# A change to a kernel

A Trainium2 kernel in raw Bass. Each change is traced through the code before it is run; then its result is given, and at the end why.

## The inputs

From the reference program:

~~~python
kernel_name = 'mk_gnn_resnorm_d1_gnn_r32_2a2f4e'
_drawn_inputs = setup_inputs
def setup_inputs(seed: int=0):
    np.random.seed(seed)
    _w = jnp.asarray
    def _rec_inputs():
        import jax
        import jax.numpy as jnp
        _gk = jax.random.key(seed)
        x = -0.000202 + 1 * jax.random.normal(jax.random.fold_in(_gk, 1), (50000, 64), jnp.float32)
        _s = jax.random.randint(jax.random.fold_in(_gk, 2), (25000,), 0, 50000, jnp.int32)
        _d = jax.random.randint(jax.random.fold_in(_gk, 3), (25000,), 0, 50000, jnp.int32)
        _loop = jnp.arange(50000, dtype=jnp.int32)
        src = jnp.concatenate([_s, _d, _loop])
        dst = jnp.concatenate([_d, _s, _loop])
        _o = jnp.argsort(dst, stable=True)
        src = src[_o]
        dst = dst[_o]
        return (x, src, dst)
    x, src, dst = _rec_inputs()
    def _L0_gnn_setup():
        import jax, jax.numpy as jnp
        import numpy as np
        N_NODES = 3125
        N_EDGES = 50000
        D = 64
        def _ngcf_conv(x, W1, W2, src, dst, n_nodes):
            ones = jnp.ones(src.shape[0], dtype=x.dtype)
            deg_out = jnp.clip(jax.ops.segment_sum(ones, src, num_segments=n_nodes), 1.0)
            deg_in = jnp.clip(jax.ops.segment_sum(ones, dst, num_segments=n_nodes), 1.0)
            norm = jax.lax.rsqrt(deg_out[src] * deg_in[dst])
            h_src = x[src]
            h_dst = x[dst]
            msg = (h_src @ W1 + h_src * h_dst @ W2) * norm[:, None]
            agg = jax.ops.segment_sum(msg, dst, num_segments=n_nodes)
            return x @ W1 + agg
        key = jax.random.key(seed)
        ks = jax.random.split(key, 8)
        s = 1.0 / np.sqrt(D)
        return {'x': jax.random.normal(ks[0], (N_NODES, D), dtype=jnp.float32), 'edge_src': jax.random.randint(ks[1], (N_EDGES,), 0, N_NODES, dtype=jnp.int32), 'edge_dst': jax.random.randint(ks[2], (N_EDGES,), 0, N_NODES, dtype=jnp.int32), 'W1_1': jax.random.normal(ks[3], (D, D), dtype=jnp.float32) * s, 'W2_1': jax.random.normal(ks[4], (D, D), dtype=jnp.float32) * s, 'W1_2': jax.random.normal(ks[5], (D, D), dtype=jnp.float32) * s, 'W2_2': jax.random.normal(ks[6], (D, D), dtype=jnp.float32) * s}
    _L0_gnn_all = _L0_gnn_setup()
    _L0_gnn_in = {k: v for k, v in _L0_gnn_all.items() if k in ('W1_1', 'W2_1', 'W1_2', 'W2_2')}
    del _L0_gnn_all
    return {'x': x, 'src': src, 'dst': dst, 'L0_gnn_W1_1': _L0_gnn_in['W1_1'], 'L0_gnn_W2_1': _L0_gnn_in['W2_1'], 'L0_gnn_W1_2': _L0_gnn_in['W1_2'], 'L0_gnn_W2_2': _L0_gnn_in['W2_2']}
def setup_inputs(seed=0):
    import zlib
    import numpy as np
    out = dict(_drawn_inputs(seed))
    spreads = {}
    factors = {}
    for name, (base, spread) in spreads.items():
        noise = np.random.default_rng([zlib.crc32(name.encode()), seed]).standard_normal(out[name].shape)
        drawn = base * np.exp(spread * noise) if base else spread * noise
        out[name] = jnp.asarray(drawn.astype(out[name].dtype))
    for name, factor in factors.items():
        out[name] = (out[name] * factor).astype(out[name].dtype)
    return out
~~~

## The kernel

This version passes the check below. Parts that the changes do not touch are left out, as marked.

~~~python
from contextlib import ExitStack
import numpy as np
import concourse.bass as bass
from concourse import mybir
P = 128
N_NODES, D, N_EDGES = 50000, 64, 100000
EPS = 1e-5
F32 = mybir.dt.float32
I32 = mybir.dt.int32
F16 = mybir.dt.float16
BF16 = mybir.dt.bfloat16
ALU = mybir.AluOpType
ACT = mybir.ActivationFunctionType
AX = mybir.AxisListType
TILES = 392
FULL_TILES = N_NODES // P
LAST_ROWS = N_NODES - FULL_TILES * P
ROW = D + 1
# ... lines 19 to 21 left out
CHUNKS = 398
LOW = 1024
def band(c):
    return range(max(0, (P * c - REACH) // CAP + 1), min(TILES - 1, (P * c + P - 1) // CAP) + 1)
RUN = 8 * P
EB = RUN // P
EP = -(-N_EDGES // RUN)
RAWS = EP * EB
LAST_RUN = N_EDGES - (EP - 1) * RUN
FULL_RUNS = 96
NO_EDGE = 65536
# ... lines 33 to 47 stand in the diff
X_LOADS = [(a, a + 33) for a in range(0, X_FIRST, 33)] + [(a, min(a + 42, FULL_TILES)) for a in range(X_FIRST, FULL_TILES, 42)]
assert EP == sum(FRAME_PS) and EP == FULL_RUNS + 2 and X_LOADS[-1][1] == FULL_TILES
def top(a):
    return a.bitcast(BF16).rearrange("p (d two) -> p d two", two=2)[:, :, 1]
def tops(a):
    return top(a.rearrange("p c d -> p (c d)")).rearrange("p (c d) -> p c d", d=D)
def prepare(nc, x, src, dst, tables, keepers):
    k = keepers
    with ExitStack() as ctx:
        def sb(name, shape, dt=F32):
            return ctx.enter_context(nc.sbuf_tensor("a_" + name, shape, dt))
        def sem(name):
            return ctx.enter_context(nc.semaphore("a_" + name))
        flat = k.xh[:, :, :].rearrange("p t d -> p (t d)")
        at = [X_FIRST * ROW]
        def scratch(width=RUN, dt=F32):
            a = flat[0:EP, at[0]:at[0] + width]
            at[0] += width
            return a if dt is F32 else a.bitcast(dt)
        d_i, s_i, num = scratch(RUN + 2, I32), scratch(RUN, I32), scratch()
        kb, tile_i, ahead, base = scratch(), scratch(RUN, I32), scratch(), scratch()
        is_self, step_up, drop_i, shifted_i = scratch(), scratch(), scratch(RUN, I32), scratch(RUN, I32)
        target_i, slane_i, low_i, number = scratch(RUN, I32), scratch(RUN, I32), scratch(RUN, I32), scratch()
        lane_i, col_i, stile_i, node_f = tile_i, num.bitcast(I32), drop_i, number
        lane, col, stile, slane, low, number_h = (scratch(RUN // 2, F16) for _ in range(6))
        assert at[0] <= FULL_TILES * ROW
# ... lines 74 to 89 stand in the diff
        built, consts, zero_out = sem("built"), sem("consts"), sem("zero_out")
        made, kept_made, float_made, shifted_made, number_made = (sem(n) for n in ("made", "kept_made", "float_made", "shifted_made", "number_made"))
# ... lines 92 to 97 stand in the diff
        tail_made, table_out = sem("tail_made"), sem("table_out")
        x_in = [sem(f"x_in{i}") for i in range(len(X_LOADS) + 1)]
        block = ctx.enter_context(nc.Block())
        x_full = x[0:FULL_TILES * P, :].rearrange("(t p) d -> p t d", p=P)
        table = tables[0][1:1 + P * TILES, :].rearrange("(p t) d -> p (t d)", p=P)
# ... lines 103 to 113 stand in the diff
            sp.dma_start(d_i[0:FULL_RUNS, 0:RUN + 1], rows).then_inc(dst_in, 16)
            sp.wait_ge(padded, 1)
            sp.dma_start(d_i[FULL_RUNS:FULL_RUNS + 1, 0:RUN + 1], dst[FULL_RUNS * RUN:(FULL_RUNS + 1) * RUN + 1].unsqueeze(0)).then_inc(dst_in, 16)
            sp.dma_start(d_i[EP - 1:EP, 0:LAST_RUN], dst[(EP - 1) * RUN:N_EDGES].unsqueeze(0)).then_inc(dst_in, 16)
            def load(i):
                a, b = X_LOADS[i]
                sp.dma_start(k.xh[:, a:b, 0:D], x_full[:, a:b, :]).then_inc(x_in[i], 16)
            early = sum(b <= X_FIRST for _, b in X_LOADS)
# ... lines 122 to 134 left out
            for n, (a, b) in enumerate(NORM_TILES):
                sp.wait_ge(norm_made, n + 1)
                for i, (first, last) in enumerate(X_LOADS):
                    if a < last and first < b:
                        sp.wait_ge(x_in[i], 16)
                if b == TILES:
# ... lines 141 to 144 left out
            sp.wait_ge(table_out, 16 * len(NORM_TILES))
        @block.gpsimd
        def _(pool):
            G = nc.gpsimd
            free = dict(allow_small_or_imprecise_dtypes=True)
            G.iota(num, pattern=[[1, RUN]], base=0, channel_multiplier=RUN, **free).then_inc(built, 1)
            pool.wait_ge(built, 1)
            G.affine_select(out=num, in_=num, compare_op=ALU.is_ge, fill=float(NO_EDGE), base=N_EDGES - 1,
                            pattern=[[-1, RUN]], channel_multiplier=-RUN).then_inc(num_made, 1)
            G.memset(k.ident[:, :], 0.0).then_inc(built, 1)
            pool.wait_ge(built, 2)
            G.affine_select(out=k.ident[:, :], in_=k.ident[:, :], compare_op=ALU.not_equal, fill=1.0,
                            base=0, pattern=[[-1, P]], channel_multiplier=1).then_inc(built, 1)
            G.memset(step16[:, :], 0.0).then_inc(built, 1)
            G.memset(wrap16[:, :], 0.0).then_inc(built, 1)
            pool.wait_ge(built, 3)
            G.tensor_copy(ident16[:, :], k.ident[:, :]).then_inc(consts, 1)
# ... lines 162 to 168 stand in the diff
            pool.wait_ge(built, 6)
            G.tensor_scalar(number_h, number, float(LOW), 1.0 / 64, ALU.add, ALU.mult).then_inc(number_made, 1)
            G.iota(win_s[:, :, :], pattern=[[1, WIN + max(FRAME_SHIFT)], [0, FRAME_PS[0]]], base=-BACK, channel_multiplier=0, **free).then_inc(consts, 1)
            G.iota(win_n[:, :, :], pattern=[[1, WIN], [0, FRAME_PS[0]]], base=-BACK - SHIFT, channel_multiplier=0, **free).then_inc(consts, 1)
            G.affine_select(out=step16[:, :], in_=step16[:, :], compare_op=ALU.not_equal, fill=64.0,
                            base=0, pattern=[[-1, P]], channel_multiplier=1).then_inc(built, 1)
            pool.wait_ge(built, 7)
            G.affine_select(out=step16[:, :], in_=step16[:, :], compare_op=ALU.not_equal, fill=-64.0,
                            base=1, pattern=[[-1, P]], channel_multiplier=1).then_inc(consts, 1)
            G.affine_select(out=wrap16[:, :], in_=wrap16[:, :], compare_op=ALU.not_equal, fill=-64.0,
                            base=1 - P, pattern=[[P, P]], channel_multiplier=1).then_inc(consts, 1)
            for i in range(0, LOW + 4 * P, LOW):
# ... lines 181 to 186 stand in the diff
                for b in range(EB):
                    last = nc.tensor.transpose(half(a)[:, b * EP:(b + 1) * EP], ARRAYS[a][:, b * P:(b + 1) * P], ident16[0:EP, 0:EP])
                last.then_inc(turned, 1)
            pe.wait_ge(base_made, 1)
            pe.wait_ge(built, 3)
            nc.tensor.transpose(bank[6][0:1, 0:EP], base[:, RUN - 1:RUN], k.ident[0:EP, 0:EP]).then_inc(base_up, 1)
            pe.wait_ge(carry_made, 1)
            nc.tensor.matmul(bank[7][0:EP, 0:1], carry_row[0:1, 0:EP], k.ones[0:1, 0:1], start=True, stop=True).then_inc(carry_down, 1)
            pe.wait_ge(consts, 1)
            for a in range(5):
                pe.wait_ge(halves_made, a + 1)
                array(a)
# ... lines 199 to 238 stand in the diff
        def _(act):
            A = nc.scalar.activation
            rows = src[0:FULL_RUNS * RUN].rearrange("(p j) -> p j", j=RUN)
            act.dma_start(s_i[0:FULL_RUNS, :], rows).then_inc(src_in, 16)
            act.wait_ge(padded, 2)
            act.dma_start(s_i[FULL_RUNS:FULL_RUNS + 1, :], src[FULL_RUNS * RUN:(FULL_RUNS + 1) * RUN].unsqueeze(0)).then_inc(src_in, 16)
            act.dma_start(s_i[EP - 1:EP, 0:LAST_RUN], src[(EP - 1) * RUN:N_EDGES].unsqueeze(0)).then_inc(src_in, 16)
            def copy(a):
                act.wait_ge(turned, a + 1)
                A(COPIES[a][:, :], half(a)[:, 0:RAWS], ACT.Copy).then_inc(copied, 1)
            act.wait_ge(dst_in, 48)
            A(node_f, d_i[:, 0:RUN], ACT.Copy).then_inc(float_made, 1)
            act.wait_ge(ints_made, 1)
            A(lane, lane_i, ACT.Copy).then_inc(halves_made, 1)
# ... lines 253 to 258 stand in the diff
            A(slane, slane_i, ACT.Identity, bias=k.ones[0:EP, :]).then_inc(halves_made, 1)
            copy(2)
            act.wait_ge(ints_made, 5)
# ... lines 262 to 272 stand in the diff
            n = [0]
            def step(ins):
                n[0] += 1
                ins.then_inc(made, 1)
                dve.wait_ge(made, n[0])
            V.memset(d_i[FULL_RUNS:EP, LAST_RUN:RUN + 1], NO_EDGE).then_inc(padded, 1)
            V.memset(s_i[FULL_RUNS:EP, LAST_RUN:RUN], 0).then_inc(padded, 1)
# ... lines 280 to 285 stand in the diff
            V.memset(carry_row[:, :], 0.0)
            V.memset(zero[:, :], 0.0)
            V.memset(k.grid[:, :, :], 0.0)
            V.memset(node_grid[:, :], 0.0)
            step(V.memset(k.number16[:, 0:1], (LOW + 1) / 64))
            own, after = d_i[:, 0:RUN], d_i[:, 1:RUN + 1]
            dve.wait_ge(num_made, 1)
            dve.wait_ge(dst_in, 48)
            V.tensor_tensor(kb, num, own, ALU.subtract).then_inc(kept_made, 1)
            V.tensor_single_scalar(tile_i, own, 7, op=ALU.logical_shift_right).then_inc(kept_made, 1)
            dve.wait_ge(kept_made, 2)
            step(V.scalar_tensor_tensor(ahead, tile_i, float(CAP), kb, ALU.mult, ALU.subtract))
            V.tensor_tensor_scan(base, ahead, ahead, 0.0, ALU.max, ALU.max).then_inc(base_made, 1)
# ... lines 299 to 301 left out
            step(V.tensor_copy(base_row[:, :], bank[6][0:1, 0:EP]))
            V.tensor_tensor_scan(carry_row[:, 1:EP + 1], base_row[:, :], base_row[:, :], 0.0, ALU.max, ALU.max).then_inc(carry_made, 1)
            step(V.tensor_tensor(step_up, after, own, ALU.subtract))
            step(V.scalar_tensor_tensor(drop_i, step_up, 0.0, is_self, ALU.not_equal, ALU.mult))
            dve.wait_ge(carry_down, 1)
            step(V.tensor_copy(carry[:, :], bank[7][0:EP, 0:1]))
            step(V.scalar_tensor_tensor(target_i, base, carry[:, :], kb, ALU.max, ALU.add))
# ... lines 309 to 315 left out
            def hots(i):
                f, b0, nb = PIECES[i]
                if i >= 3:
                    dve.wait_ge(piece_placed, i - 2)
                w = FRAME_PS[f]
                V.tensor_tensor(hot[i % 3][:, :, 0:nb * w].rearrange("q l (b p) -> q l b p", b=nb), lanes[:, :, 0:w].unsqueeze(2).to_broadcast([P, P, nb, w]),
                                by_raw(lane_t, f, b0, nb).unsqueeze(1).to_broadcast([P, P, nb, w]), ALU.is_equal).then_inc(hots_made, 1)
            def spreads(f):
                w = FRAME_PS[f]
                shape = [P, WIN, EB, w]
# ... lines 326 to 351 stand in the diff
                dve.wait_ge(root_made, i + 1)
                step(V.reciprocal(r, r))
                step(V.tensor_tensor(q, r, r, ALU.mult))
                step(V.tensor_tensor(q, q, d, ALU.mult))
                step(V.tensor_scalar(q, q, -0.5, 1.5, ALU.mult, ALU.add))
                V.tensor_tensor(k.xh[:, a:b, D], r, q, ALU.mult).then_inc(norm_made, 1)
            def row_numbers(a, b):
                step(V.scalar_tensor_tensor(row_f[:, a:b], k.grid[:, 1, BACK + a:BACK + b], float(TILES), k.grid[:, 0, BACK + a:BACK + b], ALU.mult, ALU.add))
                step(V.tensor_scalar(row_f[:, a:b], row_f[:, a:b], float(-TILES), 0.0, ALU.add, ALU.max))
                V.tensor_single_scalar(k.row_i[:, a:b], row_f[:, a:b], float(P * TILES), op=ALU.min)
            V.tensor_reduce(k.extreme[0:EP, 1:2], step_up, AX.X, ALU.min).then_inc(checked, 1)
            step(V.scalar_tensor_tensor(is_self, base, carry[:, :], ahead, ALU.max, ALU.subtract))
            V.tensor_reduce(k.extreme[0:EP, 0:1], is_self, AX.X, ALU.max).then_inc(checked, 1)
            dve.wait_ge(copied, 1)
# ... lines 366 to 403 stand in the diff
BATCH = [8] * 49 + [4, 2]
FIRST = [sum(BATCH[:b]) for b in range(len(BATCH) + 1)]
BATCHES = len(BATCH)
GROUP = [(t, t + 8) for t in range(0, TILES - 8, 8)] + [(TILES - 8, TILES - 4), (TILES - 4, TILES)]
GROUPS = len(GROUP)
GN = 8
RING = 4
BANKS = 3
COUNT_AT = [{b: b for b in range(0, 44, 2)}, {b: b for b in range(1, 45, 2)}]
for l, late in enumerate(([44, 46], [45, 47, 48, 49, 50])):
    for i, b in enumerate(late):
# ... lines 415 to 417 left out
END_TILE = TILES - 24
# ... lines 419 to 424 left out
assert FIRST[-1] == CHUNKS
def batch_of(chunk):
    return max(b for b in range(BATCHES) if FIRST[b] <= chunk)
BEGINS = [CAP * a // P for a, _ in GROUP]
ENDS = [batch_of(min(CHUNKS - 1, (CAP * (b - 1) + REACH - 1) // P)) for _, b in GROUP]
GROUP_OF = [g for g, (a, b) in enumerate(GROUP) for _ in range(a, b)]
def ended(s):
    return [g for g in range(GROUPS) if ENDS[g] == s]
def layer(nc, l, x, out, tables, flag, keepers):
    k = keepers
    with ExitStack() as ctx:
        def sb(name, shape, dt=F32):
            return ctx.enter_context(nc.sbuf_tensor(f"c{l}_" + name, shape, dt))
        def sem(name):
            return ctx.enter_context(nc.semaphore(f"c{l}_" + name))
        def ps(name, shape):
            return ctx.enter_context(nc.psum_tensor(f"c{l}_" + name, shape, F32))
# ... lines 442 to 444 left out
        hot_l, hot_t = sb("hot_l", [P, 8, P], F16), sb("hot_t", [P, 8, TILES], F16)
# ... lines 446 to 448 left out
        own_end = sb("own_end", [P, TILES - END_TILE, D])
        if l == 0:
# ... lines 451 to 453 left out
            filled, here, checks = sb("filled", [P, CHUNKS]), sb("here", [P, TILES]), sb("checks", [P, 2])
# ... lines 455 to 463 left out
        split, sel_made, summed, own_made, scaled_made, sums_made, uv_made, turned, uvt_made, multiplied = (sem(n) for n in (
            "split", "sel_made", "summed", "own_made", "scaled_made", "sums_made", "uv_made", "turned", "uvt_made", "multiplied"))
        rows_scaled, rest_made, y_made, step_made = (sem(n) for n in ("rows_scaled", "rest_made", "y_made", "step_made"))
        z_made, total_made, centred, squared, var_made, std_made, rstd_made = (sem(n) for n in (
            "z_made", "total_made", "centred", "squared", "var_made", "std_made", "rstd_made"))
        hidden_made, flat_made, high_made, rests_made, middle_made = (sem(n) for n in ("hidden_made", "flat_made", "high_made", "rests_made", "middle_made"))
        hots_made, counted, cleared = sem("hots_made"), sem("counted"), sem("cleared")
        tally_made, tallied = sem("tally_made"), sem("tallied")
        own_end_made, end_in, end_total, settled, w_made, last_made = (sem(n) for n in (
            "own_end_made", "end_in", "end_total", "settled", "w_made", "last_made"))
        gathered = [sem(f"gathered{j}") for j in range(RING)]
        stored, res_in = [sem(f"stored{j}") for j in range(4)], [sem(f"res_in{j}") for j in range(3)]
# ... lines 476 to 486 left out
        b0, b1, b2 = range(BATCHES - 3, BATCHES)
# ... lines 488 to 490 left out
        def done(eng, s, v):
            if v > 0:
                eng.wait_ge(s, v)
        def landed(eng, b):
            eng.wait_ge(gathered[b % RING], 16 * sum(BATCH[b % RING:b + 1:RING]))
        def wide(g):
            return GROUP[g][1] - GROUP[g][0]
# ... lines 498 to 502 left out
        def _(sp):
# ... lines 504 to 545 left out
        def _(pool):
# ... lines 547 to 553 left out
        def _(pe):
# ... lines 555 to 572 left out
            def count(b):
                pe.wait_ge(hots_made, COUNTS[l].index(b) + 1)
# ... lines 575 to 627 left out
        def _(act):
            A = nc.scalar.activation
# ... lines 630 to 640 left out
            def scale(g):
# ... lines 642 to 653 left out
            def relu(g):
                a, b = GROUP[g]
                w, bank = b - a, p_out[g % 2]
# ... lines 657 to 659 left out
                else:
                    act.wait_ge(multiplied, g + 1)
                    A(k.xh[:, a:b, 0:D], bank[:, 0:w, :], ACT.Relu).then_inc(hidden_made, 1)
# ... lines 663 to 669 left out
                A(three(y[:, g % 4, 0:w])[0], from_rows, ACT.Copy).then_inc(high_made, 1)
            def middle(g):
# ... lines 672 to 675 left out
                if g in END_GROUPS:
                    A(second, tops(flat_rest[:, g % 2, 0:w]), ACT.Copy).then_inc(middle_made, 1)
                    A(k.xh[:, a:b, 0:D], p_out[g % 2][:, 0:w, :], ACT.Relu).then_inc(hidden_made, 1)
                else:
                    A(second, p_out[g % 2][:, 0:w], ACT.Copy).then_inc(middle_made, 1)
            def square(g):
                act.wait_ge(centred, g + 1)
                done(act, var_made, g)
                A(sq[:, 0:wide(g)], z[:, g % 4, 0:wide(g)], ACT.Square).then_inc(squared, 1)
            def deviate(g):
                act.wait_ge(var_made, g + 1)
                A(std[:, g % 4], var[:, g % 4], ACT.Sqrt, bias=k.eps[:, :], scale=1.0 / D).then_inc(std_made, 1)
# ... lines 688 to 750 left out
        def _(dve):
# ... lines 752 to 765 left out
            def cut(b):
# ... lines 767 to 769 left out
                V.tensor_tensor(yr[:, j, 0:n], rows[:, b % RING, 0:n, 0:D], rows[:, b % RING, 0:n, D:ROW].to_broadcast([P, n, D]), ALU.mult).then_inc(rows_scaled, 1)
                dve.wait_ge(rows_scaled, b + 1)
                high = yr[:, j, 0:n].rearrange("p c d -> p (c d)")
                V.tensor_tensor(rest[:, j, 0:n].rearrange("p c d -> p (c d)"), high, top(high), ALU.subtract).then_inc(rest_made, 1)
                dve.wait_ge(rest_made, b + 1)
                low = rest[:, j, 0:n].rearrange("p c d -> p (c d)")
                V.tensor_tensor(lo[:, j, 0:n].rearrange("p c d -> p (c d)"), low, top(low), ALU.subtract).then_inc(split, 1)
            def rests(g):
                bank = p_out[g % 2][:, 0:wide(g)]
                dve.wait_ge(high_made, g + 1)
                V.tensor_tensor(bank, bank, three(y[:, g % 4, 0:wide(g)])[0], ALU.subtract).then_inc(rests_made, 1)
            def last_parts(g):
                first, second, third = three(y[:, g % 4, 0:wide(g)])
                dve.wait_ge(middle_made, g + 1)
                V.tensor_tensor(third, p_out[g % 2][:, 0:wide(g)], second, ALU.subtract).then_inc(y_made, 1)
            def hots(b):
                i = COUNTS[l].index(b)
                n, c = BATCH[b], FIRST[b]
                done(dve, counted, i)
                for m in range(n):
                    slot = slice(BACK + c + m, BACK + c + m + 1)
                    V.tensor_scalar(hot_l[:, m], k.place[:, 0:P], k.grid[:, 1, slot], None, ALU.is_equal)
                    last = V.tensor_scalar(hot_t[:, m], k.place[:, 0:TILES], k.grid[:, 0, slot], None, ALU.is_equal)
                last.then_inc(hots_made, 1)
            def join(g):
                w, bank = wide(g), p_sum[g % BANKS]
# ... lines 796 to 802 left out
                V.tensor_tensor(bank[:, 0:w], bank[:, 0:w], own_rows, ALU.add).then_inc(sums_made, 1)
            def norms(g):
                a, b = GROUP[g]
                return k.xh[:, a:b, D:ROW].to_broadcast([P, b - a, D])
            def scale(g):
                bank = p_sum[g % BANKS][:, 0:wide(g)]
                dve.wait_ge(sums_made, g + 1)
                V.tensor_tensor(bank, bank, norms(g), ALU.mult).then_inc(scaled_made, 1)
            def end_rows(g):
# ... lines 812 to 815 left out
                V.scalar_tensor_tensor(flat[:, j, 0:w], p_out[j][:, 0:w], 0.0, norms(g), ALU.max, ALU.mult).then_inc(flat_made, 1)
                dve.wait_ge(flat_made, g + 1)
                done(dve, middle_made, g - 1)
                V.tensor_tensor(flat_rest[:, j, 0:w], flat[:, j, 0:w], tops(flat[:, j, 0:w]), ALU.subtract).then_inc(rests_made, 1)
                dve.wait_ge(rests_made, g + 1)
                done(dve, stored[g % 4], 16 * (g // 4))
                V.tensor_tensor(three(y[:, g % 4, 0:w])[2], flat_rest[:, j, 0:w], tops(flat_rest[:, j, 0:w]), ALU.subtract).then_inc(y_made, 1)
            def normalize(g):
# ... lines 824 to 826 left out
                V.tensor_tensor(y[:, g % 4, 0:w], z[:, j, 0:w], rstd[:, j, 0:w].unsqueeze(2).to_broadcast([P, w, D]), ALU.mult).then_inc(last_made, 1)
            def products(g):
                a, b = GROUP[g]
                w, j, bank = b - a, g % 2, p_sum[g % BANKS]
# ... lines 831 to 834 left out
                V.tensor_tensor(uv[:, j, 0:w, 1, :], bank[:, 0:w], h, ALU.mult).then_inc(uv_made, 1)
            def centre_weights():
                step(V.tensor_reduce(w_total[:, :], k.wcat[:, 1, :], AX.X, ALU.add))
                step(V.tensor_scalar(w_total[:, :], w_total[:, :], 1.0 / D, None, ALU.mult))
                V.tensor_scalar(w_centred[:, :], k.wcat[:, 1, :], w_total[:, :], None, ALU.subtract).then_inc(w_made, 1)
            def settle(i):
                a, t = res_end[:, 8 * i:8 * i + 8], total_end[:, 8 * i:8 * i + 8]
                dve.wait_ge(end_in, 32)
                V.tensor_reduce(t, a, AX.X, ALU.add).then_inc(end_total, 1)
                dve.wait_ge(end_total, i + 1)
                V.scalar_tensor_tensor(a, t.unsqueeze(2).to_broadcast([P, 8, D]), -1.0 / D, a, ALU.mult, ALU.add).then_inc(settled, 1)
            def centre_end(g):
# ... lines 847 to 849 left out
                V.tensor_tensor(z[:, g % 4, 0:wide(g)], at_end(res_end, g), p_out[g % 2][:, 0:wide(g)], ALU.add).then_inc(centred, 1)
            def centre(g):
# ... lines 852 to 855 left out
                bank = p_out[g % 2][:, 0:w]
                V.tensor_tensor(bank, res[:, r, 0:w], bank, ALU.add).then_inc(z_made, 1)
                dve.wait_ge(z_made, g + 1)
                V.tensor_reduce(total[:, j, 0:w], bank, AX.X, ALU.add).then_inc(total_made, 1)
                dve.wait_ge(total_made, g + 1)
                V.scalar_tensor_tensor(z[:, j, 0:w], total[:, j, 0:w].unsqueeze(2).to_broadcast([P, w, D]), -1.0 / D, bank,
                                       ALU.mult, ALU.add).then_inc(centred, 1)
            def vary(g):
                w, j = wide(g), g % 4
                dve.wait_ge(squared, g + 1)
                V.tensor_reduce(var[:, j, 0:w], sq[:, 0:w], AX.X, ALU.add).then_inc(var_made, 1)
# ... lines 867 to 877 left out
            def verdict():
# ... lines 879 to 883 left out
                V.tensor_reduce(k.tally[:, 3:4], differs[:, :], AX.X, ALU.add).then_inc(tally_made, 1)
# ... lines 885 to 982 left out
GP = 125
G_CHUNKS = N_EDGES // GP
G_TILES = N_NODES // GP
# ... lines 986 to 990 left out
def general_path(nc, x, src, dst, weights, out, dram, run_if):
    with ExitStack() as ctx:
        def sb(name, shape, dt=F32):
            return ctx.enter_context(nc.sbuf_tensor("g_" + name, shape, dt))
        def sem(name):
            return ctx.enter_context(nc.semaphore("g_" + name))
        ident, before = sb("ident", [GP, GP]), sb("before", [GP, GP])
# ... lines 998 to 1006 left out
        deg, root, norm, newton = (sb(n, [GP, 2, G_TILES]) for n in ("deg", "root", "norm", "newton"))
# ... lines 1008 to 1012 left out
        p_sum = ctx.enter_context(nc.psum_tensor("g_p_sum", [GP, 512], F32))
        p_turn = [ctx.enter_context(nc.psum_tensor(f"g_p_turn{h}", [P, 512], F32)) for h in range(2)]
        p_out = ctx.enter_context(nc.psum_tensor("g_p_out", [GP, 512], F32))
        made, consts, cleared, w_in = sem("made"), sem("consts"), sem("cleared"), sem("w_in")
        key_in, key_spread, key_turned, same_made = sem("key_in"), sem("key_spread"), sem("key_turned"), sem("same_made")
        gathered, summed, total_made, added = sem("gathered"), sem("summed"), sem("total_made"), sem("added")
        deg_in, deg_made, rooted = sem("deg_in"), sem("deg_made"), sem("rooted")
        group_in, sums_in, uv_made, turned, uvt_made = sem("group_in"), sem("sums_in"), sem("uv_made"), sem("turned"), sem("uvt_made")
        multiplied, act_made, centred, squared = sem("multiplied"), sem("act_made"), sem("centred"), sem("squared")
        var_made, std_made, group_made, group_out = sem("var_made"), sem("std_made"), sem("group_made"), sem("group_out")
        hidden_out = sem("hidden_out")
        block = ctx.enter_context(nc.Block())
        by_lane = "(p t) d -> p t d"
# ... lines 1026 to 1031 left out
        def _(sp):
            with run_if(sp):
# ... lines 1034 to 1036 left out
                def keys(n):
                    with sp.Fori(0, G_CHUNKS) as c:
                        sp.dma_start(key_i[:, :], PASSES[n][0][bass.ds(c * GP, GP)].unsqueeze(1)).then_inc(key_in, 16)
                        sp.dma_start(from_i[:, :], src[bass.ds(c * GP, GP)].unsqueeze(1)).then_inc(key_in, 16)
                        sp.wait_ge(added, 16 * c + 16 * (1 + n * G_CHUNKS))
# ... lines 1042 to 1045 left out
                sp.wait_ge(added, 16 * 2 * G_CHUNKS)
                for k in range(2):
                    sp.dma_start(deg[:, k, :], dram[f"g_deg{k}"][0:N_NODES, :].rearrange("(p t) one -> p (t one)", p=GP)).then_inc(deg_in, 16)
# ... lines 1049 to 1071 left out
        def _(pool):
            with run_if(pool):
# ... lines 1074 to 1078 left out
                nc.gpsimd.affine_select(out=ident[:, :], in_=ident[:, :], compare_op=ALU.not_equal, fill=1.0,
                                        base=0, pattern=[[-1, GP]], channel_multiplier=1).then_inc(consts, 1)
                nc.gpsimd.affine_select(out=before[:, :], in_=before[:, :], compare_op=ALU.is_gt, fill=0.0,
                                        base=0, pattern=[[-1, GP]], channel_multiplier=1).then_inc(consts, 1)
# ... lines 1083 to 1113 left out
        def _(pe):
# ... lines 1115 to 1143 left out
        def _(act):
# ... lines 1145 to 1159 left out
        def _(dve):
            with run_if(dve):
# ... lines 1162 to 1197 left out
                def spread(k, g):
# ... lines 1199 to 1248 left out
        k.place = keep("place", [P, LOW + 4 * P], F16, ctx)
# ... lines 1250 to 1252 left out
        k.number16 = keep("number16", [P, TILES + 1], F16, ctx)
        k.deg = keep("deg", [P, TILES], F32, ctx)
# ... lines 1255 to 1260 left out
        def keep(name, shape, dt=F32, stack=last):
# ... lines 1262 to 1287 left out
~~~

## The check

Each version is built for the chip and then run in the instruction-level simulator with its race detector on. The run must end, and the outputs must be finite and agree with the reference within bounds. A version can fail by a data race, a semaphore race, a deadlock, NaN or inf, wrong values, a read of memory that it has not written, or a refusal by the build. The simulator fills memory that was never written with NaN and refuses most reads of bytes that still belong to an earlier tile. The race detector takes semaphore waits and drains, with what follows from them, as order. Queue order serves between TensorE's matmuls and transposes, except in the row-tile case below; on another engine it does not order a compute instruction's write after an earlier compute instruction's read, whatever the distance. It also counts as data races, when nothing orders them, two engines on one PSUM bank and 32-partition quadrant, reads included; two matmuls from different row tiles of one tiling mode into one bank and quadrant; and two Pool instructions in which different Q7 cores both read or both write the same 16 partitions, the cores being counted from each operand's start partition. A wait on an engine's compute instruction covers its earlier compute instructions. Most reads of SBUF or PSUM bytes last written under another tensor's name are refused, padding included.

## Change 1, to the kernel above

~~~diff
--- before.py
+++ after.py
@@ -33,15 +33,32 @@
 SHIFT = TILES
 WIN = 7
 BACK = 3
-FRAME_PS = [14] * 6 + [8, 4, 2]
+FRAME_PS = [12, 12, 12, 12, 12, 12, 12, 8, 4, 2]
+SIGNED = (3, 6, 7)
 FRAME_P0 = [sum(FRAME_PS[:k]) for k in range(len(FRAME_PS) + 1)]
 FRAMES = len(FRAME_PS)
 FRAME_TILE = [4 * p for p in FRAME_P0]
 FRAME_SHIFT = [round((FRAME_TILE[k] + FRAME_TILE[k + 1]) / 2 * (CAP - P) / P) for k in range(FRAMES)]
+FRAME_BANK = [0, 1, 2, 3, 0, 1, 5, 6, 2, 3]
+DEGREE_BANK, UNDO_BANK = 7, 4
+SPREAD_ORDER = [0, 3, 1, 2, 6, 4, 5, 7, 8, 9]
+SPREAD_IN = [0, 1, 0, 2, 1, 0, 3, 2, 1, 0]
+SPREAD_OVER = {f: max(e for e in SPREAD_ORDER[:i] if SPREAD_IN[e] == SPREAD_IN[f]) for i, f in enumerate(SPREAD_ORDER)
+               if any(SPREAD_IN[e] == SPREAD_IN[f] for e in SPREAD_ORDER[:i])}
 SPAN = 64
-PIECES = [(k, b, 4) for k in range(7) for b in (0, 4)] + [(7, 0, 8), (8, 0, 8)]
-LAST_PIECE = [max(i for i, p in enumerate(PIECES) if p[0] == k) for k in range(FRAMES)]
-NORM_FRAMES = [1, 3, 5, 6, 7, 8]
+PIECES = [(k, b, 4) for k in (0, 1, 2, 4, 5) for b in (0, 4)] + [(8, 0, 8), (9, 0, 8)]
+LAST_PIECE = {f: max(i for i, p in enumerate(PIECES) if p[0] == f) for f, _, _ in PIECES}
+UNITS = [(f, b, q) for f in SIGNED for b in range(EB) for q in range(FRAME_PS[f] // 4)]
+FIRST_UNIT = {f: min(u for u, unit in enumerate(UNITS) if unit[0] == f) for f in SIGNED}
+LAST_UNIT = {f: max(u for u, unit in enumerate(UNITS) if unit[0] == f) for f in SIGNED}
+UNIT_RING = 4
+UNIT_AT = [48 + 33 * u // 5 for u in range(len(UNITS))]
+UNDO_AT = {216: 0, 376: 1, 500: 2}
+LIFT_AT = {26: 0, 50: 1, 64: 2}
+NUMBER_AT = {22: 0, 42: 1}
+ROOT_AT = {39: 0, 53: 1}
+NORM_FRAMES = [1, 3, 5, 7, 8, 9]
+DIFFER_AT = {260: 0, 330: 1, 505: 2}
 NORM_END = [FRAME_TILE[k + 1] - BACK for k in NORM_FRAMES[:-1]] + [TILES]
 NORM_TILES = [(a, b) for a, b in zip([0] + NORM_END, NORM_END)]
 X_FIRST = 99
@@ -74,16 +91,20 @@
         base_row, carry_row, carry = sb("base_row", [1, EP]), sb("carry_row", [1, EP + 1]), sb("carry", [EP, 1])
         ident16, step16, wrap16 = (sb(n, [P, P], F16) for n in ("ident16", "step16", "wrap16"))
         lanes = sb("lanes", [P, P, FRAME_PS[0]], F16)
-        home = sb("home", [P, RAWS], F16)
+        lane_next = sb("lane_next", [P, EB, sum(FRAME_PS[f] for f in SIGNED)])
+        signs = [sb(f"signs{j}", [P, 4, P], F16) for j in range(UNIT_RING)]
+        past, undo, summed_up = sb("past", [P, 1]), sb("undo", [P, P]), sb("summed_up", [P, 4, SPAN])
         win_s, win_n = sb("win_s", [P, WIN + max(FRAME_SHIFT), FRAME_PS[0]], F16), sb("win_n", [P, WIN, FRAME_PS[0]], F16)
         lane_t, rel_t = sb("lane_t", [P, RAWS], F16), sb("rel_t", [P, RAWS], F16)
         value_t = [sb(f"value_t{a}", [P, RAWS], F16) for a in range(4)]
         hot = [sb(f"hot{j}", [P, P, 4 * FRAME_PS[0]], F16) for j in range(3)]
+        home = hot[2][:, :, :].rearrange("p l r -> p (l r)")[:, 0:RAWS]
         near_s, near_n = sb("near_s", [P, WIN, EB * FRAME_PS[0]], F16), sb("near_n", [P, WIN, EB * FRAME_PS[0]], F16)
-        spread = [sb(f"spread{j}", [P, 4, WIN, EB * FRAME_PS[0]], F16) for j in range(2)]
+        spread = [sb(f"spread{j}", [P, 4, WIN, EB * FRAME_PS[0]], F16) for j in range(4)]
         node_grid = sb("node_grid", [P, TILES + SPAN])
-        root, square = sb("root", [P, TILES]), sb("square", [P, TILES])
+        root = sb("root", [P, TILES])
         row_f = sb("row_f", [P, CHUNKS])
+        square = row_f[:, 0:TILES]
         zero, nil = sb("zero", [1, THREE]), sb("nil", [P, 4 * SPAN], F16)
         bank = [ctx.enter_context(nc.psum_tensor(f"a_bank{i}", [P, 512], F32)) for i in range(8)]
         padded, num_made, dst_in, src_in, w_in = sem("padded"), sem("num_made"), sem("dst_in"), sem("src_in"), sem("w_in")
@@ -92,6 +113,8 @@
         base_made, base_up, carry_made, carry_down = sem("base_made"), sem("base_up"), sem("carry_made"), sem("carry_down")
         ints_made, halves_made, turned, copied, rel_made, checked = (sem(n) for n in (
             "ints_made", "halves_made", "turned", "copied", "rel_made", "checked"))
+        undo_step, undo_made, next_made = sem("undo_step"), sem("undo_made"), sem("next_made")
+        signs_made, unit_placed, lifted, undone = (sem(n) for n in ("signs_made", "unit_placed", "lifted", "undone"))
         hots_made, spread_made, piece_placed, added = sem("hots_made"), sem("spread_made"), sem("piece_placed"), sem("added")
         number16_made, differed, deg_made, root_made, norm_step, norm_made = (sem(n) for n in (
             "number16_made", "differed", "deg_made", "root_made", "norm_step", "norm_made"))
@@ -103,11 +126,21 @@
         half = lambda b: bank[b][:, :].bitcast(F16)
         ARRAYS = [lane, col, stile, slane, low, number_h]
         COPIES = {0: lane_t, 2: value_t[0], 3: value_t[1], 4: value_t[2], 5: value_t[3]}
-        FRAME_BANK = [0, 1, 2, 3, 4, 5, 6, 0, 1]
         def by_raw(a, f, b0=0, n=EB):
             return a[:, :].rearrange("q (b p) -> q b p", b=EB)[:, b0:b0 + n, FRAME_P0[f]:FRAME_P0[f + 1]]
         def frame(f):
             return bank[FRAME_BANK[f]][:, 0:4 * SPAN].rearrange("p (a c) -> p a c", a=4)
+        def columns(f):
+            return 4 * FRAME_PS[f] + WIN - 1
+        def unsummed(f):
+            if f in SIGNED:
+                return bank[UNDO_BANK][:, 0:4 * columns(f)].rearrange("p (a c) -> p a c", a=4)
+            return frame(f)[:, :, 0:columns(f)]
+        def all_placed(eng, f):
+            if f in SIGNED:
+                eng.wait_ge(unit_placed, LAST_UNIT[f] + 1)
+            else:
+                eng.wait_ge(piece_placed, LAST_PIECE[f] + 1)
         @block.sync
         def _(sp):
             rows = bass.AP(dst.tensor, 0, [[RUN, FULL_RUNS], [1, RUN + 1]])
@@ -162,7 +195,7 @@
             G.iota(lanes[:, :, :], pattern=[[1, P], [0, FRAME_PS[0]]], base=0, channel_multiplier=0, **free).then_inc(consts, 1)
             pool.wait_ge(dst_in, 48)
             G.tensor_scalar(shifted_i, d_i[:, 0:RUN], float(-SHIFT * P), None, ALU.add).then_inc(shifted_made, 1)
-            G.iota(home[:, :], pattern=[[1, EB // 2], [0, 2], [4, EP]], base=0, channel_multiplier=0, **free).then_inc(consts, 1)
+            G.iota(home, pattern=[[1, EB // 2], [0, 2], [4, EP]], base=0, channel_multiplier=0, **free).then_inc(consts, 1)
             pool.wait_ge(kept_made, 1)
             pool.wait_ge(float_made, 1)
             G.tensor_tensor(number, kb, node_f, ALU.subtract).then_inc(built, 1)
@@ -181,6 +214,16 @@
                 n = min(LOW, LOW + 4 * P - i)
                 last = G.iota(k.place[:, i:i + n], pattern=[[1, n]], base=1, channel_multiplier=0, **free)
             last.then_inc(consts, 1)
+            G.memset(undo[:, :], 0.0).then_inc(undo_step, 1)
+            pool.wait_ge(undo_step, 1)
+            G.affine_select(out=undo[:, :], in_=undo[:, :], compare_op=ALU.not_equal, fill=0.5,
+                            base=0, pattern=[[-1, P]], channel_multiplier=1).then_inc(undo_step, 1)
+            pool.wait_ge(undo_step, 2)
+            G.affine_select(out=undo[:, :], in_=undo[:, :], compare_op=ALU.not_equal, fill=-0.5,
+                            base=-1, pattern=[[-1, P]], channel_multiplier=1).then_inc(undo_step, 1)
+            pool.wait_ge(undo_step, 3)
+            G.affine_select(out=undo[:, :], in_=undo[:, :], compare_op=ALU.not_equal, fill=0.5,
+                            base=P - 1, pattern=[[-1, P]], channel_multiplier=P).then_inc(undo_made, 1)
         @block.tensor
         def _(pe):
             def array(a):
@@ -199,40 +242,68 @@
             pe.wait_ge(number_made, 1)
             array(5)
             def clear(f):
-                if f in (0, 7):
-                    pe.wait_ge(copied, 1)
-                elif f in (1, 8):
+                if f in (0, 2, 3):
+                    pe.wait_ge(copied, max(f, 1))
+                elif f == 1:
                     pe.wait_ge(rel_made, 1)
-                elif f < 6:
-                    pe.wait_ge(copied, f)
-                if f >= 7:
-                    pe.wait_ge(added, f - 6)
+                elif f == 6:
+                    pe.wait_ge(copied, 5)
+                elif f == 7:
+                    pe.wait_ge(carry_made, 1)
+                elif f == 9:
+                    pe.wait_ge(lifted, 1)
+                else:
+                    pe.wait_ge(added, {4: 0, 5: 1, 8: 2}[f] + 1)
                 nc.tensor.matmul(frame(f), nil[:, 0:P], nil[:, :].rearrange("p (a c) -> p a c", a=4), start=True, stop=False, skip_group_check=True)
-            def place(i):
-                f, b0, nb = PIECES[i]
-                if i == 0 or PIECES[i - 1][0] != f:
+                pe.wait_ge(spread_made, SPREAD_ORDER.index(f) + 1)
+            def put(f, b, p, by_lane, stop):
+                w0 = 4 * p + b // 2
+                return nc.tensor.matmul(frame(f)[:, :, w0:w0 + WIN], by_lane, spread[SPREAD_IN[f]][:, :, :, b * FRAME_PS[f] + p],
+                                        start=False, stop=stop, skip_group_check=True)
+            def place_unit(u):
+                f, b, q = UNITS[u]
+                if u == FIRST_UNIT[f]:
                     clear(f)
-                    pe.wait_ge(spread_made, f + 1)
-                pe.wait_ge(hots_made, i + 1)
-                n = FRAME_PS[f]
-                for b in range(b0, b0 + nb):
-                    for p in range(n):
-                        w0 = 4 * p + b // 2
-                        last = nc.tensor.matmul(frame(f)[:, :, w0:w0 + WIN], hot[i % 3][:, :, (b - b0) * n + p], spread[f % 2][:, :, :, b * n + p],
-                                                start=False, stop=i == LAST_PIECE[f] and b == b0 + nb - 1 and p == n - 1, skip_group_check=True)
-                last.then_inc(piece_placed, 1)
+                pe.wait_ge(signs_made, u + 1)
+                for r in range(4):
+                    last = put(f, b, 4 * q + r, signs[u % UNIT_RING][:, r, :], u == LAST_UNIT[f] and r == 3)
+                last.then_inc(unit_placed, 1)
+            def undo_sums(i):
+                f = SIGNED[i]
+                pe.wait_ge(lifted, i + 1)
+                if i == 0:
+                    pe.wait_ge(undo_made, 1)
+                    pe.wait_ge(copied, 4)
+                else:
+                    pe.wait_ge(added, SIGNED[i - 1] + 1)
+                nc.tensor.matmul(unsummed(f), undo[:, :], summed_up[:, :, 0:columns(f)], start=True, stop=True).then_inc(undone, 1)
             def differ(n):
                 a, b = NORM_TILES[n]
                 pe.wait_ge(number16_made, n + 1)
                 if n == 0:
                     pe.wait_ge(consts, 7)
-                nc.tensor.matmul(bank[7][:, a:b], step16[:, :], k.number16[:, a + 1:b + 1], start=True, stop=False, skip_group_check=True)
-                nc.tensor.matmul(bank[7][:, a:b], wrap16[:, :], k.number16[:, a:b], start=False, stop=True, skip_group_check=True).then_inc(differed, 1)
-            for i in range(len(PIECES)):
-                place(i)
-                for n, f in enumerate(NORM_FRAMES[:-2]):
-                    if i == LAST_PIECE[f] + 1:
-                        differ(n)
+                nc.tensor.matmul(bank[DEGREE_BANK][:, a:b], step16[:, :], k.number16[:, a + 1:b + 1], start=True, stop=False, skip_group_check=True)
+                nc.tensor.matmul(bank[DEGREE_BANK][:, a:b], wrap16[:, :], k.number16[:, a:b], start=False, stop=True, skip_group_check=True).then_inc(differed, 1)
+            raw = 0
+            for i, (f, b0, nb) in enumerate(PIECES):
+                if b0 == 0:
+                    clear(f)
+                pe.wait_ge(hots_made, i + 1)
+                n = FRAME_PS[f]
+                for b in range(b0, b0 + nb):
+                    for p in range(n):
+                        last = put(f, b, p, hot[i % 3][:, :, (b - b0) * n + p], i == LAST_PIECE[f] and b == b0 + nb - 1 and p == n - 1)
+                        if b == b0 + nb - 1 and p == n - 1:
+                            last.then_inc(piece_placed, 1)
+                        for u in range(len(UNITS)):
+                            if UNIT_AT[u] == raw:
+                                place_unit(u)
+                        if raw in UNDO_AT:
+                            undo_sums(UNDO_AT[raw])
+                        if raw in DIFFER_AT:
+                            differ(DIFFER_AT[raw])
+                        raw += 1
+            differ(3)
             differ(4)
             differ(5)
         @block.scalar
@@ -253,6 +324,12 @@
             act.wait_ge(ints_made, 2)
             A(col, col_i, ACT.Copy, scale=1.0 / P).then_inc(halves_made, 1)
             copy(0)
+            at = 0
+            for f in SIGNED:
+                n = FRAME_PS[f]
+                last = A(lane_next[:, :, at:at + n], by_raw(half(0)[:, 0:RAWS], f), ACT.Identity, bias=past[:, :])
+                at += n
+            last.then_inc(next_made, 1)
             act.wait_ge(ints_made, 3)
             A(stile, stile_i, ACT.Identity, bias=k.ones[0:EP, :]).then_inc(halves_made, 1)
             act.wait_ge(ints_made, 4)
@@ -262,11 +339,41 @@
             A(low, low_i, ACT.Identity, bias=k.ones[0:EP, :]).then_inc(halves_made, 1)
             for a in range(3, 6):
                 copy(a)
-            for n, (a, b) in enumerate(NORM_TILES):
+            def number16(n):
+                a, b = NORM_TILES[n]
                 act.wait_ge(added, NORM_FRAMES[n] + 1)
                 A(k.number16[:, a + 1:b + 1], node_grid[:, BACK + a:BACK + b], ACT.Copy).then_inc(number16_made, 1)
+            def deg_root(n):
+                a, b = NORM_TILES[n]
                 act.wait_ge(deg_made, n + 1)
                 A(root[:, a:b], k.deg[:, a:b], ACT.Sqrt).then_inc(root_made, 1)
+            def sign(u):
+                f, b, q = UNITS[u]
+                at = sum(FRAME_PS[e] for e in SIGNED if e < f) + 4 * q
+                if u >= UNIT_RING:
+                    act.wait_ge(unit_placed, u - UNIT_RING + 1)
+                for r in range(4):
+                    last = A(signs[u % UNIT_RING][:, r, :], k.place[:, 0:P], ACT.Sign, bias=lane_next[:, b, at + r:at + r + 1], scale=-1.0)
+                last.then_inc(signs_made, 1)
+            def lift(i):
+                f = SIGNED[i]
+                act.wait_ge(unit_placed, LAST_UNIT[f] + 1)
+                if i:
+                    act.wait_ge(undone, i)
+                A(summed_up[:, :, 0:columns(f)], frame(f)[:, :, 0:columns(f)], ACT.Copy).then_inc(lifted, 1)
+            act.wait_ge(consts, 8)
+            act.wait_ge(next_made, 1)
+            for u in range(len(UNITS)):
+                sign(u)
+                if u + 1 in LIFT_AT:
+                    lift(LIFT_AT[u + 1])
+                if u + 1 in NUMBER_AT:
+                    number16(NUMBER_AT[u + 1])
+                if u + 1 in ROOT_AT:
+                    deg_root(ROOT_AT[u + 1])
+            for n in range(2, len(NORM_TILES)):
+                number16(n)
+                deg_root(n)
         @block.vector
         def _(dve):
             V = nc.vector
@@ -280,6 +387,7 @@
             V.memset(k.ones[:, :], 1.0)
             V.memset(nil[:, :], 0.0)
             V.memset(k.xh[:, FULL_TILES:TILES, :], 0.0).then_inc(tail_made, 1)
+            V.memset(past[:, :], 1.5)
             V.memset(k.eps[:, :], EPS)
             V.memset(k.tally[:, :], 0.0)
             V.memset(k.extreme[:, :], 0.0)
@@ -326,26 +434,28 @@
                 wide = lambda a: a[:, :, 0:EB * w].rearrange("q w (b p) -> q w b p", b=EB)
                 rel = by_raw(rel_t, f).unsqueeze(1).to_broadcast(shape)
                 if f:
-                    dve.wait_ge(spread_made, f)
+                    dve.wait_ge(spread_made, SPREAD_ORDER.index(f))
                 V.tensor_tensor(wide(near_s), rel, win_s[:, FRAME_SHIFT[f]:FRAME_SHIFT[f] + WIN, 0:w].unsqueeze(2).to_broadcast(shape), ALU.is_equal)
                 step(V.tensor_tensor(wide(near_n), rel, win_n[:, :, 0:w].unsqueeze(2).to_broadcast(shape), ALU.is_equal))
-                if f >= 2:
-                    dve.wait_ge(piece_placed, LAST_PIECE[f - 2] + 1)
+                if f in SPREAD_OVER:
+                    all_placed(dve, SPREAD_OVER[f])
                 for a in range(4):
-                    last = V.tensor_tensor(wide(spread[f % 2][:, a]), wide((near_s, near_n)[a == 3]), by_raw(value_t[a], f).unsqueeze(1).to_broadcast(shape), ALU.mult)
+                    last = V.tensor_tensor(wide(spread[SPREAD_IN[f]][:, a]), wide((near_s, near_n)[a == 3]), by_raw(value_t[a], f).unsqueeze(1).to_broadcast(shape), ALU.mult)
                 last.then_inc(spread_made, 1)
             def add(f):
-                dve.wait_ge(piece_placed, LAST_PIECE[f] + 1)
-                t = FRAME_TILE[f]
-                m = 4 * FRAME_PS[f] + WIN - 1
+                if f in SIGNED:
+                    dve.wait_ge(undone, SIGNED.index(f) + 1)
+                else:
+                    dve.wait_ge(piece_placed, LAST_PIECE[f] + 1)
+                t, m = FRAME_TILE[f], columns(f)
                 s = k.grid[:, :, t + FRAME_SHIFT[f]:t + FRAME_SHIFT[f] + m]
-                V.tensor_tensor(s, s, frame(f)[:, 0:3, 0:m], ALU.add)
-                V.tensor_tensor(node_grid[:, t:t + m], node_grid[:, t:t + m], frame(f)[:, 3, 0:m], ALU.add).then_inc(added, 1)
+                V.tensor_tensor(s, s, unsummed(f)[:, 0:3, :], ALU.add)
+                V.tensor_tensor(node_grid[:, t:t + m], node_grid[:, t:t + m], unsummed(f)[:, 3, :], ALU.add).then_inc(added, 1)
                 dve.wait_ge(added, f + 1)
             def degrees(i):
                 a, b = NORM_TILES[i]
                 dve.wait_ge(differed, i + 1)
-                V.tensor_scalar(k.deg[:, a:b], bank[7][:, a:b], 2.0, 1.0, ALU.add, ALU.max).then_inc(deg_made, 1)
+                V.tensor_scalar(k.deg[:, a:b], bank[DEGREE_BANK][:, a:b], 2.0, 1.0, ALU.add, ALU.max).then_inc(deg_made, 1)
             def norms(i):
                 a, b = NORM_TILES[i]
                 r, q, d = root[:, a:b], square[:, a:b], k.deg[:, a:b]
@@ -366,38 +476,51 @@
             dve.wait_ge(consts, 5)
             hots(0)
             dve.wait_ge(turned, 2)
-            V.tensor_tensor(rel_t[:, :], half(1)[:, 0:RAWS], home[:, :], ALU.subtract).then_inc(rel_made, 1)
+            V.tensor_tensor(rel_t[:, :], half(1)[:, 0:RAWS], home, ALU.subtract).then_inc(rel_made, 1)
             dve.wait_ge(rel_made, 1)
             dve.wait_ge(copied, 5)
             spreads(0)
             hots(1)
-            for f in range(1, 6):
-                spreads(f)
-                hots(2 * f)
-                add(f - 1)
-                hots(2 * f + 1)
-                if f - 1 in NORM_FRAMES:
-                    degrees(NORM_FRAMES.index(f - 1))
-                if f - 2 in NORM_FRAMES:
-                    norms(NORM_FRAMES.index(f - 2))
+            spreads(3)
+            hots(2)
+            spreads(1)
+            hots(3)
+            add(0)
+            hots(4)
+            spreads(2)
+            hots(5)
+            add(1)
             spreads(6)
-            hots(12)
+            spreads(4)
+            hots(6)
+            add(2)
+            degrees(0)
+            hots(7)
+            add(3)
+            norms(0)
+            spreads(5)
+            hots(8)
+            degrees(1)
+            hots(9)
+            spreads(7)
+            add(4)
+            norms(1)
+            spreads(8)
+            hots(10)
+            hots(11)
             add(5)
-            hots(13)
-            spreads(7)
+            add(6)
+            spreads(9)
             degrees(2)
-            hots(14)
+            row_numbers(0, CHUNKS - 80)
+            add(7)
             norms(2)
-            add(6)
-            spreads(8)
-            hots(15)
+            add(8)
             degrees(3)
-            row_numbers(0, CHUNKS - 40)
             norms(3)
-            add(7)
-            add(8)
+            add(9)
             degrees(4)
-            row_numbers(CHUNKS - 40, CHUNKS)
+            row_numbers(CHUNKS - 80, CHUNKS)
             degrees(5)
             norms(4)
             norms(5)
~~~

### Trace

1. Hunks in order.
 - Constants: ten frames in place of nine, SIGNED frames 3, 6 and 7, FRAME_BANK, ring and order tables, PIECES, UNITS, and the *_AT schedules.
 - Buffers: `lane_next`, `signs` (4), `past`, `undo` and `summed_up` are new. `home` becomes part of `hot[2]`, `spread` gets four slots, and `square` becomes part of `row_f`.
 - Semaphores: `undo_step`, `undo_made`, `next_made`, `signs_made`, `unit_placed`, `lifted`, `undone`.
 - Pool builds `undo`. TensorE interleaves units, undo matmuls and `differ`. ScalarE makes `lane_next`, `signs` and `lift`, and reorders `number16` and `deg_root`. VectorE memsets `past`, indexes `spread` by SPREAD_IN, adds from `unsummed`, and gets a new order.

2. Constants. FRAME_PS sums to 7*12+14 = 98 = EP. FRAME_TILE is 0, 48, 96, 144, 192, 240, 288, 336, 368, 384, 392. NORM_TILES is (0,93), (93,189), (189,285), (285,365), (365,381), (381,392), still six. Pieces: five frames of two 48-raw pieces (raws 0..479), frame 8 in 480..511, frame 9 in 512..527, twelve in all. Units: 24+24+16 = 64, with UNIT_AT running 48, 54, ..., 199 (u=23), 206 (u=24), 358 (u=47), 364 (u=48), 463 (u=63). All lie below 528, so every unit is placed.

3. Is the sign arithmetic right? `place` holds l+1 and the bias holds lane+1.5, so Sign sees lane-l+0.5, which is never zero. The result is +1 for l <= lane, else -1. Then S[l]-S[l+1] = 2T[l], and S[127]+S[0] = 2T[127]. `undo` needs 0.5 on p=j, -0.5 on p=j+1, and 0.5 at (0,127). The selects fill where p-j=0, p-j-1=0 and 127+128p-j=0, which match. The three `undo_step` waits (1, 2, 3) order the chain. Values are integers or 64ths with small sums, exact in fp32, and both matmul operands are F32.

4. `past` and `lane_next`. Is `past` written before ScalarE reads it? `copy(0)` waits `turned` 1, and that transpose follows `pe.wait_ge(base_made, 1)`, a VectorE instruction queued after the memset; the order carries through. `lane_next` reads bank 0 after `copied` reaches 1, yet `clear(0)` waits only `copied` 1. Could TensorE clear bank 0 under that read? TensorE first passes `pe.wait_ge(halves_made, a + 1)` for a=2, and the third increment is the `stile` activation, issued after the `lane_next` ones. A wait on an engine's compute instruction covers its earlier compute instructions, so the read is over. Offsets 0, 12, 24 agree between writer and `sign`, and `act.wait_ge(next_made, 1)` stands before the bias reads.

5. Banks, which the Trainium skill's PSUM page asks to be kept apart per bank and quadrant.
 - Frames 2, 3: `copied` 2, 3 are the copies out of banks 2, 3. Frame 1 waits `rel_made`. Frame 6 takes bank 5 after `copied` 5. Frame 7 takes bank 6 after `carry_made`, which follows the `base_row` copy.
 - Frames 4, 5, 8 wait `added` 1, 2, 3 for the former users 0, 1, 2. Frame 9 takes bank 3 after `lifted` 1, the only reader of frame 3's sums.
 - Bank 4: the first undo waits `copied` 4, later ones `added` 4 and 7, the adds of frames 3 and 6.
 - Bank 7: could `differ(n+1)` write while `degrees(n)` reads? On ScalarE the order is number16(0) at 22, deg_root(0) at 39, number16(1) at 42, deg_root(1) at 53, then alternating. Each `deg_root` waits `deg_made`, so the next `number16` follows the read.
 Interleaved accumulation groups sit in different banks, so no start flag clears another group's bits.

6. Rings. SPREAD_OVER comes out 2:0, 4:1, 5:2, 7:3, 8:4, 9:5. For 7 the wait is `unit_placed` 24; the others wait `piece_placed` of the last piece. VectorE's spreads run 0, 3, 1, 2, 6, 4, 5, 7, 8, 9, equal to SPREAD_ORDER, so the counts in `clear` name the right frame. `sign(u)` waits `unit_placed` u-3, the release of unit u-4. `lift(i)` waits `undone` i before rewriting `summed_up`.

7. `home` in `hot[2]`. Pool writes it under `consts` 3; VectorE passes `consts` 5 first. VectorE's `hots(2)` overwrites it after `dve.wait_ge(rel_made, 1)`, which closes the write after read.

8. `square` in `row_f`. `row_numbers(0, 318)` ends in an unwaited read of `row_f`. `add(7)` waits `added` 8 before `norms(2)` writes there. The second call covers 318..397 after `norms(3)` used 285..364; `add(9)` waits in between. `norms(4)` writes only after the waited `step(V.reciprocal(r, r))`. Are grid columns 3..320 complete? Frame 7 starts at 336 plus its shift, and frames 0 to 6 are added by then. CAP is left out, but the shift is not negative if CAP is at least P, as 398 chunks for 392 tiles imply.

9. Deadlock, early and middle.
 - Raw 48 needs spreads(3), which waits on no piece.
 - Unit 22 at raw 193 needs number16(0), so `added` 2, so piece 3 (raw 191). Open.
 - Raw 206: clear(6) needs spreads(6), after add(1), so raw 191.
 - Raw 216: lift(0) follows sign(25), which needs unit 21; the 26 signs feed units through raw 213.
 - Unit 39 at raw 305 needs deg_root(0), so degrees(0), after add(2) (raw 287) and differ(0) at 260.
 - Unit 42 at 325 needs number16(1), so add(3), after undo at 216 and hots(7), `piece_placed` 5.

10. Deadlock, late.
 - Raw 364: spreads(7) follows degrees(1) (differ at 330) and hots(9), `piece_placed` 7 at raw 335.
 - Raw 376: lift(1) follows sign(49) and unit 47 (358).
 - Raw 480: spreads(8) needs `piece_placed` 8 (raw 383) and norms(1), whose deg_root(1) follows sign(52).
 - Raw 500: `added` 7 needs add(5), raw 479, and add(6), undo at 376.
 - Raw 505: number16(2) needs `added` 6.
 - Raw 512: spreads(9) follows add(6).
 - The tail alternates: add(7) feeds differ(3), add(8) feeds differ(4), add(9) feeds differ(5), each before the degrees that need it.
 No cycle appears.

11. Shapes and space. The window's end is 4*11+3+7 = 54 = `columns`; undo is 216 columns, under one bank. `hot` shrinks by 6144 bytes, `spread` grows by 8960, and the new buffers take about 6.7 KB, less 3.1 KB for `home` and `square` and about 1 KB elsewhere, so net growth is near 5 KB. The total cannot be formed, since keepers are left out; the printed sizes come to roughly 200 KB against 208 KiB.

12. Weighing. The riskiest new access is the `lane_next` read of bank 0 beside `clear(0)`, closed by `pe.wait_ge(halves_made, a + 1)` at a=2. What remains open is the unseen space total and the omitted sync lines. The forecast is that this version passes.

Verdict before the run: it passes the check (chance of passing: 82 in 100).

### Result

The version passed the check. It also gave the right result on a Trainium2 chip.

## Why change 1 passed

A near version deadlocked:

~~~text
DeadlockException: Deadlock detected!
simulate(): machine quiescent with 33 timeline(s) still parked — deadlock:
  core 0 I-1354: parked on SemWait { wait: SyncWait { sync_type: semaphore, id: 136, ant_name: Some("a_deg_made"), wait_mode: sem_ge_imm, wait_value: Some(1), wait_reg: None }, receive_overhead_ns: 8 }
  core 0 I-1648: parked on SemWait { wait: SyncWait { sync_type: semaphore, id: 132, ant_name: Some("a_piece_placed"), wait_mode: sem_ge_imm, wait_value: Some(6), wait_reg: None }, receive_overhead_ns: 7 }
[cut]
~~~

From that version to this one:

~~~diff
--- before.py
+++ after.py
@@ -57,5 +57,5 @@
 LIFT_AT = {26: 0, 50: 1, 64: 2}
 NUMBER_AT = {22: 0, 42: 1}
-ROOT_AT = {36: 0, 53: 1}
+ROOT_AT = {39: 0, 53: 1}
 NORM_FRAMES = [1, 3, 5, 7, 8, 9]
 DIFFER_AT = {260: 0, 330: 1, 505: 2}
~~~

The weakest place is the cross-engine schedule: ScalarE issues signs, lifts, `number16` and `deg_root` in one queue, so a `deg_root` placed too early holds back signs that TensorE needs. `ROOT_AT = {39: 0, 53: 1}` keeps this right.

With 39, `deg_root(0)` follows sign(38). The first unsigned unit is 39, at raw 48 + 33*39//5 = 305. Piece 5, frame 2's second, ends at raw 287. `add(2)`, which waits `piece_placed` 6, can therefore run, then `degrees(0)`, which increments `deg_made`. `differ(0)`, at raw 260, is already issued.

With 36, `deg_root(0)` comes before sign(36). Unit 36 falls at raw 48 + 33*36//5 = 285, inside piece 5, and waits `signs_made` 37. The message shows I-1354 parked on `a_deg_made` 1, which fits `deg_root(0)`, and I-1648 parked on `a_piece_placed` 6, which fits `add(2)`. The third party, likely TensorE at unit 36's `signs_made` wait, lies in the cut part. ScalarE waits on VectorE, VectorE on TensorE, and TensorE on ScalarE.

By the same count unit 37 stands at raw 292, so 37 would also clear this cycle (not run). The rule comes from the code: its in-order queues and semaphore counts.

The trace in hindsight. The forecast was right. Step 9 decided it: "Unit 39 at raw 305 needs deg_root(0), so degrees(0), after add(2) (raw 287)" is the very margin that the near version lost. 

The pass settles the space doubt of step 11, whose "roughly 200 KB" depended partly on left-out keepers. Step 8's sign of the shift rested on a left-out CAP, inferred from the chunk count. The omitted synchronisation lines named in step 12 did no harm in this run.

To carry over. When one engine's queue mixes producers for another engine's unrolled stream with waits on a third engine, compute the stream position of the first item behind each wait and compare it with the position that the wait itself needs.
